# DLRM tower: product stage regrouped by partition quadrant over one two-bank PSUM tensor, second MLP layer split over two banks and two engines, one table fewer through one-hot matmuls, PE warm-up

A Trainium2 kernel in raw Bass, reviewed for correctness before it was run.

## The reference

~~~python
import numpy as np
import jax
import jax.numpy as jnp
def _softmax(x, axis=-1):
    return jax.nn.softmax(x, axis=axis)
def _gelu(x):
    return jax.nn.gelu(x, approximate=True)
def _silu(x):
    return jax.nn.silu(x)
def _sigmoid(x):
    return jax.nn.sigmoid(x)
def _layernorm(x, axis=-1, eps=1e-05):
    m = jnp.mean(x, axis=axis, keepdims=True)
    v = jnp.var(x, axis=axis, keepdims=True)
    return (x - m) / jnp.sqrt(v + eps)
def _scatter_add(tgt, idx, src, axis=0):
    return tgt.at[idx].add(src)
def _segment_sum(src, seg, n):
    return jax.ops.segment_sum(src, seg, n)
kernel_name = 'mk_dlrm_tower_d1_rec_r8_e1dac8'
def setup_inputs(seed: int=0):
    np.random.seed(seed)
    _w = jnp.asarray
    def _rec_inputs():
        import jax
        import jax.numpy as jnp
        _tk = jax.random.key(seed)
        ids = jnp.stack([jax.random.randint(jax.random.fold_in(_tk, 200 + f), (512,), 0, v, jnp.int32) for f, v in enumerate([1000, 1000, 125000, 12500, 1250, 1250, 1000, 1000, 1000, 1000, 1250, 1000, 1250, 1000, 1000, 1250, 12500, 1000, 12500, 1000, 12500, 1250, 1000, 1250, 1250, 1000])], axis=1)
        tbl_0 = 0.05 * jax.random.normal(jax.random.fold_in(_tk, 500 + 0), (1000, 128), jnp.float32)
        tbl_1 = 0.05 * jax.random.normal(jax.random.fold_in(_tk, 500 + 1), (1000, 128), jnp.float32)
        tbl_2 = 0.05 * jax.random.normal(jax.random.fold_in(_tk, 500 + 2), (125000, 128), jnp.float32)
        tbl_3 = 0.05 * jax.random.normal(jax.random.fold_in(_tk, 500 + 3), (12500, 128), jnp.float32)
        tbl_4 = 0.05 * jax.random.normal(jax.random.fold_in(_tk, 500 + 4), (1250, 128), jnp.float32)
        tbl_5 = 0.05 * jax.random.normal(jax.random.fold_in(_tk, 500 + 5), (1250, 128), jnp.float32)
        tbl_6 = 0.05 * jax.random.normal(jax.random.fold_in(_tk, 500 + 6), (1000, 128), jnp.float32)
        tbl_7 = 0.05 * jax.random.normal(jax.random.fold_in(_tk, 500 + 7), (1000, 128), jnp.float32)
        tbl_8 = 0.05 * jax.random.normal(jax.random.fold_in(_tk, 500 + 8), (1000, 128), jnp.float32)
        tbl_9 = 0.05 * jax.random.normal(jax.random.fold_in(_tk, 500 + 9), (1000, 128), jnp.float32)
        tbl_10 = 0.05 * jax.random.normal(jax.random.fold_in(_tk, 500 + 10), (1250, 128), jnp.float32)
        tbl_11 = 0.05 * jax.random.normal(jax.random.fold_in(_tk, 500 + 11), (1000, 128), jnp.float32)
        tbl_12 = 0.05 * jax.random.normal(jax.random.fold_in(_tk, 500 + 12), (1250, 128), jnp.float32)
        tbl_13 = 0.05 * jax.random.normal(jax.random.fold_in(_tk, 500 + 13), (1000, 128), jnp.float32)
        tbl_14 = 0.05 * jax.random.normal(jax.random.fold_in(_tk, 500 + 14), (1000, 128), jnp.float32)
        tbl_15 = 0.05 * jax.random.normal(jax.random.fold_in(_tk, 500 + 15), (1250, 128), jnp.float32)
        tbl_16 = 0.05 * jax.random.normal(jax.random.fold_in(_tk, 500 + 16), (12500, 128), jnp.float32)
        tbl_17 = 0.05 * jax.random.normal(jax.random.fold_in(_tk, 500 + 17), (1000, 128), jnp.float32)
        tbl_18 = 0.05 * jax.random.normal(jax.random.fold_in(_tk, 500 + 18), (12500, 128), jnp.float32)
        tbl_19 = 0.05 * jax.random.normal(jax.random.fold_in(_tk, 500 + 19), (1000, 128), jnp.float32)
        tbl_20 = 0.05 * jax.random.normal(jax.random.fold_in(_tk, 500 + 20), (12500, 128), jnp.float32)
        tbl_21 = 0.05 * jax.random.normal(jax.random.fold_in(_tk, 500 + 21), (1250, 128), jnp.float32)
        tbl_22 = 0.05 * jax.random.normal(jax.random.fold_in(_tk, 500 + 22), (1000, 128), jnp.float32)
        tbl_23 = 0.05 * jax.random.normal(jax.random.fold_in(_tk, 500 + 23), (1250, 128), jnp.float32)
        tbl_24 = 0.05 * jax.random.normal(jax.random.fold_in(_tk, 500 + 24), (1250, 128), jnp.float32)
        tbl_25 = 0.05 * jax.random.normal(jax.random.fold_in(_tk, 500 + 25), (1000, 128), jnp.float32)
        _rk = jax.random.fold_in(_tk, 7)
        r_dense = -0.000520686 + 1.00062 * jax.random.normal(jax.random.fold_in(_rk, 101), (512, 128), jnp.float32)
        W_top1 = 0.0456912 * jax.random.normal(jax.random.fold_in(_tk, 801), (479, 512), jnp.float32)
        W_top2 = 0.0441942 * jax.random.normal(jax.random.fold_in(_tk, 802), (512, 256), jnp.float32)
        W_top3 = 0.0625 * jax.random.normal(jax.random.fold_in(_tk, 803), (256, 1), jnp.float32)
        b_top1 = jnp.zeros((512,), jnp.float32)
        b_top2 = jnp.zeros((256,), jnp.float32)
        return (r_dense, ids, tbl_0, tbl_1, tbl_2, tbl_3, tbl_4, tbl_5, tbl_6, tbl_7, tbl_8, tbl_9, tbl_10, tbl_11, tbl_12, tbl_13, tbl_14, tbl_15, tbl_16, tbl_17, tbl_18, tbl_19, tbl_20, tbl_21, tbl_22, tbl_23, tbl_24, tbl_25, W_top1, b_top1, W_top2, b_top2, W_top3)
    r_dense, ids, tbl_0, tbl_1, tbl_2, tbl_3, tbl_4, tbl_5, tbl_6, tbl_7, tbl_8, tbl_9, tbl_10, tbl_11, tbl_12, tbl_13, tbl_14, tbl_15, tbl_16, tbl_17, tbl_18, tbl_19, tbl_20, tbl_21, tbl_22, tbl_23, tbl_24, tbl_25, W_top1, b_top1, W_top2, b_top2, W_top3 = _rec_inputs()
    def _L0_rec_setup():
        import jax, jax.numpy as jnp
        import numpy as np
        B, NUM_EMBS, D = (2048, 26, 128)
        key = jax.random.key(seed)
        k1, k2 = jax.random.split(key)
        dense = jax.random.normal(k1, (B, D), dtype=jnp.float32)
        embs = jax.random.normal(k2, (B, NUM_EMBS, D), dtype=jnp.float32)
        return {'dense': dense, 'embs': embs}
    _L0_rec_all = _L0_rec_setup()
    _L0_rec_in = {k: v for k, v in _L0_rec_all.items() if k in ()}
    del _L0_rec_all
    return {'r_dense': r_dense, 'ids': ids, 'tbl_0': tbl_0, 'tbl_1': tbl_1, 'tbl_2': tbl_2, 'tbl_3': tbl_3, 'tbl_4': tbl_4, 'tbl_5': tbl_5, 'tbl_6': tbl_6, 'tbl_7': tbl_7, 'tbl_8': tbl_8, 'tbl_9': tbl_9, 'tbl_10': tbl_10, 'tbl_11': tbl_11, 'tbl_12': tbl_12, 'tbl_13': tbl_13, 'tbl_14': tbl_14, 'tbl_15': tbl_15, 'tbl_16': tbl_16, 'tbl_17': tbl_17, 'tbl_18': tbl_18, 'tbl_19': tbl_19, 'tbl_20': tbl_20, 'tbl_21': tbl_21, 'tbl_22': tbl_22, 'tbl_23': tbl_23, 'tbl_24': tbl_24, 'tbl_25': tbl_25, 'W_top1': W_top1, 'b_top1': b_top1, 'W_top2': W_top2, 'b_top2': b_top2, 'W_top3': W_top3}
def reference(r_dense, ids, tbl_0, tbl_1, tbl_2, tbl_3, tbl_4, tbl_5, tbl_6, tbl_7, tbl_8, tbl_9, tbl_10, tbl_11, tbl_12, tbl_13, tbl_14, tbl_15, tbl_16, tbl_17, tbl_18, tbl_19, tbl_20, tbl_21, tbl_22, tbl_23, tbl_24, tbl_25, W_top1, b_top1, W_top2, b_top2, W_top3):
    import jax
    import jax.numpy as jnp
    def _L0_rec_ref(dense, embs):
        import jax, jax.numpy as jnp
        import numpy as np
        B, NUM_EMBS, D = (2048, 26, 128)
        T = jnp.concatenate([dense[:, None, :], embs], axis=1)
        N = T.shape[1]
        Z = jnp.einsum('bnd,bmd->bnm', T, T)
        iu0, iu1 = jnp.triu_indices(N, k=1)
        return Z[:, iu0, iu1]
    e = jnp.stack([tbl_0[ids[:, 0]], tbl_1[ids[:, 1]], tbl_2[ids[:, 2]], tbl_3[ids[:, 3]], tbl_4[ids[:, 4]], tbl_5[ids[:, 5]], tbl_6[ids[:, 6]], tbl_7[ids[:, 7]], tbl_8[ids[:, 8]], tbl_9[ids[:, 9]], tbl_10[ids[:, 10]], tbl_11[ids[:, 11]], tbl_12[ids[:, 12]], tbl_13[ids[:, 13]], tbl_14[ids[:, 14]], tbl_15[ids[:, 15]], tbl_16[ids[:, 16]], tbl_17[ids[:, 17]], tbl_18[ids[:, 18]], tbl_19[ids[:, 19]], tbl_20[ids[:, 20]], tbl_21[ids[:, 21]], tbl_22[ids[:, 22]], tbl_23[ids[:, 23]], tbl_24[ids[:, 24]], tbl_25[ids[:, 25]]], axis=1)
    z = _L0_rec_ref(r_dense, e)
    z = z.reshape(z.shape[0], -1)
    h = jnp.concatenate([z, r_dense], axis=1)
    h = jnp.maximum(h @ W_top1 + b_top1, 0.0)
    h = jnp.maximum(h @ W_top2 + b_top2, 0.0)
    y = h @ W_top3
    return y
_drawn_inputs = setup_inputs
def setup_inputs(seed=0):
    import zlib
    import numpy as np
    out = dict(_drawn_inputs(seed))
    spreads = {'b_top1': (0.0, 0.1), 'b_top2': (0.0, 0.1)}
    factors = {}
    for name, (base, spread) in spreads.items():
        noise = np.random.default_rng([zlib.crc32(name.encode()), seed]).standard_normal(out[name].shape)
        drawn = base * np.exp(spread * noise) if base else spread * noise
        out[name] = jnp.asarray(drawn.astype(out[name].dtype))
    for name, factor in factors.items():
        out[name] = (out[name] * factor).astype(out[name].dtype)
    return out
~~~

## The kernel before

This version passed the check below.

~~~python
from contextlib import ExitStack
import concourse.bass as bass
from concourse import mybir
F32 = mybir.dt.float32
F32R = mybir.dt.float32r
I32 = mybir.dt.int32
ALU = mybir.AluOpType
ACT = mybir.ActivationFunctionType
P = 128
B = 512
D = 128
NT = B // P
NF = 26
NH = 9
NL = NF - NH
HR = 8
NV = NF + 1
QP = 32
Q = P // QP
NG = P // Q
NPAIR = NV // 2
NPLACE = NPAIR + 1
NJ = -(-NPLACE // Q)
N1, N2 = 512, 256
C1, C2 = N1 // P, N2 // P
TC = 4
HA = 1
HD = HR - HA
RING = 6
RAW = 4
BATCH = 16
NB = NG // BATCH
def fold():
    odd, where = set(), {}
    for k in range(NPLACE):
        for i in range(NV):
            if k == NPAIR:
                j = NV - 1
            elif i == NV - 1:
                continue
            elif i // 2 == k:
                if i == 2 * k:
                    continue
                j = 2 * k
            else:
                j = 2 * k + (i % 2 if i // 2 > k else 1 - i % 2)
            if i == j:
                continue
            if k < NPAIR and j % 2:
                odd.add((k, i))
            assert (min(i, j), max(i, j)) not in where
            where[min(i, j), max(i, j)] = (k, i)
    assert len(where) == NV * (NV - 1) // 2
    return odd, where
def build(nc, ids, ids_small, row_of, take_odd, dense, small, tables, w1z, w1d, b1, w2, b2, w3, out):
    chunks = [list(range(f, min(f + TC, NL))) for f in range(0, NL, TC)]
    NC = len(chunks)
    PS = small[0].shape[0] // HR
    with ExitStack() as ctx:
        def sb(name, shape, dt=F32):
            return ctx.enter_context(nc.sbuf_tensor(name, shape, dt))
        def ps(name, shape):
            return ctx.enter_context(nc.psum_tensor(name, shape, F32))
        def sem(name):
            return ctx.enter_context(nc.semaphore(name))
        idx = sb("idx", [P, NT, NL], I32)
        ids_all = sb("ids_all", [PS, NH, B], I32)
        row_s = sb("row_s", [PS, 2, HR])
        ident = sb("ident", [P, P])
        dn = sb("dn", [P, NT, D])
        rows = sb("rows", [P, NT, NL, D])
        high = sb("high", [PS, 2, HR, D], F32R)
        low = sb("low", [PS, 2, HR, D], F32R)
        hot = sb("hot", [PS, RING, B], F32R)
        hot_a = sb("hot_a", [PS, 2, B], F32R)
        away = sb("away", [PS, 2, B])
        vec = sb("vec", [P, NT, P, NV])
        dnT = sb("dnT", [P, B])
        zT = sb("zT", [P, NT, NJ, P])
        odd_s = sb("odd_s", [P, NJ], I32)
        h1 = sb("h1", [P, C1, P])
        h2 = sb("h2", [P, C2, P])
        y = sb("y", [1, B])
        w1z_s = sb("w1z_s", [P, NJ, N1])
        w1d_s = sb("w1d_s", [P, N1])
        w2_s = sb("w2_s", [P, C1, N2])
        w3_s = sb("w3_s", [P, C2])
        b1_s = sb("b1_s", [P, C1])
        b2_s = sb("b2_s", [P, C2])
        pT = [ps(f"pT{i}", [P, TC, P]) for i in range(2)]
        pZ = [ps(f"pZ{i}", [P, BATCH, QP]) for i in range(3)]
        pH = [ps(f"pH{i}", [P, 4, P]) for i in range(2)]
        pG = ps("pG", [P, 4, P])
        def raw(o):
            return rows[0:PS, NT - 2 + o // 2 % 2, HR * (o % 2):HR * (o % 2 + 1), :]
        def pick(o):
            return pZ[o % 3].rearrange("p a b -> p (a b)")
        ids_in = sem("ids_in")
        ids_0_in = sem("ids_0_in")
        ids_all_in = sem("ids_all_in")
        row_in = sem("row_in")
        raw_in = [sem(f"raw_in{i}") for i in range(RAW)]
        high_done = sem("high_done")
        low_done = sem("low_done")
        hot_done = sem("hot_done")
        away_done = sem("away_done")
        hot_a_done = sem("hot_a_done")
        picked = sem("picked")
        pick_kept = sem("pick_kept")
        dense_in = sem("dense_in")
        w1_in = sem("w1_in")
        small_in = sem("small_in")
        got = [[sem(f"got{t}_{c}") for c in range(NC)] for t in range(NT)]
        id_zero = sem("id_zero")
        id_done = sem("id_done")
        odd_in = sem("odd_in")
        cleared = sem("cleared")
        turned = sem("turned")
        kept = [sem("kept_dve"), sem("kept_act")]
        dotted = sem("dotted")
        even_done = sem("even_done")
        spread = sem("spread")
        sum1 = sem("sum1")
        act1 = [sem("act1_dve"), sem("act1_act")]
        sum2 = sem("sum2")
        act2 = sem("act2")
        sum3 = sem("sum3")
        y_done = sem("y_done")
        stored = sem("stored")
        def bank_of(t, c):
            return 1 + t * NC + c
        def copier(n):
            return 1 if n <= NC else n % 2
        def copies_by(e, n):
            return sum(copier(m) == e for m in range(n + 1))
        def between(t, n):
            return [c for c in range(NC) if min(c, 4) == n] if t + 1 < NT else []
        def early(o):
            return [c for c in range(NC) if min(c + 1, NH - 1) == o]
        block = ctx.enter_context(nc.Block())
        @block.sync
        def _(sp):
            sp.dma_start(idx[:, :, :], ids).then_inc(ids_in, 16)
            sp.dma_start(ids_all[:, 0:1, :], ids_small[:, 0:1, :].broadcast_to([PS, 1, B])).then_inc(ids_0_in, 16)
            sp.dma_start(odd_s[:, :], take_odd).then_inc(odd_in, 16)
            sp.dma_start(dn[:, :, :], dense.rearrange("(t p) d -> p t d", p=P)).then_inc(dense_in, 16)
            for o in range(1, NH):
                if o >= RAW:
                    sp.wait_ge(low_done, o - RAW + 1)
                sp.dma_start(raw(o), small[o].rearrange("(p r) d -> p r d", r=HR)).then_inc(raw_in[o % RAW], 16)
                if o == 1:
                    sp.dma_start(ids_all[:, 1:NH, :],
                                 ids_small[:, 1:NH, :].broadcast_to([PS, NH - 1, B])).then_inc(ids_all_in, 16)
            sp.dma_start(w1z_s[:, :, :], w1z).then_inc(w1_in, 16)
            sp.dma_start(w1d_s[:, :], w1d).then_inc(w1_in, 16)
            sp.dma_start(w2_s[:, :, :], w2.rearrange("(k p) n -> p k n", p=P)).then_inc(small_in, 16)
            sp.dma_start(w3_s[:, :], w3).then_inc(small_in, 16)
            sp.dma_start(b1_s[:, :], b1).then_inc(small_in, 16)
            sp.dma_start(b2_s[:, :], b2).then_inc(small_in, 16)
            sp.wait_ge(y_done, NT)
            sp.dma_start(out, y[:, :]).then_inc(stored, 16)
            sp.wait_ge(stored, 16)
        @block.gpsimd
        def _(pool):
            pool.memset(ident[:, :], 1.0).then_inc(id_zero, 1)
            pool.wait_ge(id_zero, 1)
            pool.affine_select(out=ident[:, :], in_=ident[:, :], compare_op=ALU.is_equal, fill=0.0, base=0,
                               pattern=[[-1, P]], channel_multiplier=1).then_inc(id_done, 1)
            pool.wait_ge(ids_in, 16)
            for t in range(NT):
                if t == NT - 2:
                    pool.wait_ge(low_done, NH)
                for c in range(NC):
                    for f in chunks[c]:
                        pool.indirect_dma_start(
                            rows[:, t, f, :], None, tables[f],
                            bass.IndirectOffsetOnAxis(ap=idx[:, t, f:f + 1], axis=0)).then_inc(got[t][c], 16)
        @block.tensor
        def _(pe):
            def turn(t, c):
                n = bank_of(t, c)
                pe.wait_ge(got[t][c], 16 * len(chunks[c]))
                if n >= 2:
                    e = copier(n - 2)
                    pe.wait_ge(kept[e], copies_by(e, n - 2))
                for k, f in enumerate(chunks[c]):
                    last = pe.transpose(pT[n % 2][:, k, :], rows[:, t, f, :], ident[:, :])
                last.then_inc(turned, 1)
            def pick_rows(o):
                if o >= 3:
                    pe.wait_ge(pick_kept, o - 2)
                pe.wait_ge(low_done, o + 1)
                for k in range(HR):
                    if k < HD:
                        pe.wait_ge(hot_done, o * HD + k + 1)
                        block = hot[:, (o * HD + k) % RING, :]
                    else:
                        pe.wait_ge(hot_a_done, o * HA + k - HD + 1)
                        block = hot_a[:, (o * HA + k - HD) % 2, :]
                    for part in (high, low):
                        last = pe.matmul(pick(o), part[:, o % 2, k, :], block,
                                         start=(k == 0 and part is high), stop=(k == HR - 1 and part is low))
                    last.then_inc(picked, 1)
            def dots(t, b):
                m = t * NB + b
                if b == 0:
                    for e in range(2):
                        pe.wait_ge(kept[e], copies_by(e, bank_of(t, NC - 1)))
                if m == 0:
                    pe.wait_ge(pick_kept, NH)
                if m >= 3:
                    pe.wait_ge(spread, m - 2)
                for g in range(BATCH):
                    for q in range(Q):
                        v = vec[:, t, q * NG + b * BATCH + g, :]
                        last = pe.matmul(pZ[m % 3][QP * q:QP * q + NV, g, 0:NV], v, v, start=True, stop=True)
                last.then_inc(dotted, 1)
            def layer1_dense(t):
                if t == 0:
                    pe.wait_ge(w1_in, 32)
                else:
                    for e in range(2):
                        pe.wait_ge(act1[e], t)
                for n in range(C1):
                    pe.matmul(pH[n // 2][:, n % 2, :], w1d_s[:, n * P:(n + 1) * P], dnT[:, t * P:(t + 1) * P],
                              start=(n % 2 == 0), stop=False, skip_group_check=True)
            def layer1(t, n):
                if n == 0:
                    pe.wait_ge(spread, (t + 1) * NB)
                for j in range(NJ):
                    last = pe.matmul(pH[n // 2][:, n % 2, :], w1z_s[:, j, n * P:(n + 1) * P], zT[:, t, j, :],
                                     start=False, stop=(j == NJ - 1), skip_group_check=True)
                if n % 2:
                    last.then_inc(sum1, 1)
            def layer2(t):
                if t == 0:
                    pe.wait_ge(small_in, 64)
                else:
                    pe.wait_ge(y_done, t)
                for n in range(C2):
                    for k in range(C1):
                        if n == 0 and k % 2 == 0:
                            pe.wait_ge(act1[k // 2], t + 1)
                        last = pe.matmul(pG[:, n, :], w2_s[:, k, n * P:(n + 1) * P], h1[:, k, :],
                                         start=(k == 0), stop=(k == C1 - 1), skip_group_check=True)
                last.then_inc(sum2, 1)
            def layer3(t):
                pe.wait_ge(act2, t + 1)
                for k in range(C2):
                    last = pe.matmul(pG[0:1, C2, :], w3_s[:, k:k + 1], h2[:, k, :],
                                     start=(k == 0), stop=(k == C2 - 1), skip_group_check=True)
                last.then_inc(sum3, 1)
            pe.wait_ge(id_done, 1)
            pe.wait_ge(dense_in, 16)
            for t in range(NT):
                last = pe.transpose(pT[0][:, t, :], dn[:, t, :], ident[:, :])
            last.then_inc(turned, 1)
            for o in range(NH):
                pick_rows(o)
                for c in early(o):
                    turn(0, c)
            for t in range(NT):
                dots(t, 0)
                for c in between(t, 0):
                    turn(t + 1, c)
                dots(t, 1)
                layer1_dense(t)
                if t:
                    layer2(t - 1)
                for c in between(t, 1):
                    turn(t + 1, c)
                for n in range(C1):
                    layer1(t, n)
                    if t and n == 1:
                        layer3(t - 1)
                    if n < C1 - 1:
                        for c in between(t, n + 2):
                            turn(t + 1, c)
            layer2(NT - 1)
            layer3(NT - 1)
        def batch_part(t, b, q, g, odd):
            w = len(range(g, NPAIR if odd else NPLACE, Q))
            c = 2 * g + odd
            at = q * NG + b * BATCH
            to = zT[QP * g:QP * g + NV, t, 0:w, at:at + BATCH]
            of = pZ[(t * NB + b) % 3][QP * q:QP * q + NV, :, c:c + 2 * Q * (w - 1) + 1:2 * Q]
            mask = odd_s[QP * g:QP * g + NV, 0:w].unsqueeze(2).broadcast_to([NV, w, BATCH])
            return to, mask, of.rearrange("p b j -> p j b")
        def places(t, c):
            s, w = 1 + NH + c * TC, len(chunks[c])
            return vec[:, t, :, s:s + w], pT[bank_of(t, c) % 2][:, 0:w, :].rearrange("p s b -> p b s")
        @block.vector
        def _(dve):
            def keep(t, c):
                n = bank_of(t, c)
                if copier(n) == 0:
                    dve.wait_ge(turned, n + 1)
                    to, of = places(t, c)
                    dve.tensor_copy(to, of).then_inc(kept[0], 1)
            def split_low(o):
                dve.wait_ge(high_done, o + 1)
                if o >= 2:
                    dve.wait_ge(picked, (o - 1) * HR)
                dve.tensor_tensor(low[:, o % 2, :, :], raw(o), high[:, o % 2, :, :].bitcast(F32),
                                  ALU.subtract).then_inc(low_done, 1)
            def spread_odd(t, b):
                m = t * NB + b
                if m == 0:
                    dve.wait_ge(odd_in, 16)
                for q in range(Q):
                    dve.wait_ge(even_done, m * Q + q + 1)
                    for g in range(Q):
                        to, mask, of = batch_part(t, b, q, g, 1)
                        last = dve.copy_predicated(to, mask, of)
                last.then_inc(spread, 1)
            def relu1(t):
                if t == 0:
                    dve.wait_ge(small_in, 64)
                dve.wait_ge(sum1, 2 * t + 1)
                for k in range(2):
                    last = dve.tensor_scalar(h1[:, k, :], pH[0][:, k, :], b1_s[:, k:k + 1], 0.0, ALU.add, ALU.max)
                last.then_inc(act1[0], 1)
            def relu2(t):
                dve.wait_ge(sum2, t + 1)
                for k in range(C2):
                    last = dve.tensor_scalar(h2[:, k, :], pG[:, k, :], b2_s[:, k:k + 1], 0.0, ALU.add, ALU.max)
                last.then_inc(act2, 1)
            def keep_y(t):
                dve.wait_ge(sum3, t + 1)
                dve.tensor_copy(y[:, t * P:(t + 1) * P], pG[0:1, C2, :]).then_inc(y_done, 1)
            dve.wait_ge(row_in, 16)
            dve.wait_ge(ids_0_in, 16)
            for o in range(NH):
                if o == 1:
                    dve.wait_ge(ids_all_in, 16)
                for k in range(HD):
                    if k == HD // 2:
                        split_low(o)
                    n = o * HD + k
                    if n >= RING:
                        before = n - RING
                        dve.wait_ge(picked, before // HD * HR + before % HD + 1)
                    dve.tensor_scalar(hot[:, n % RING, :], ids_all[:, o, :], row_s[:, 0, k:k + 1], None,
                                      ALU.is_equal).then_inc(hot_done, 1)
            for t in range(NT):
                spread_odd(t, 0)
                for c in between(t, 0):
                    keep(t + 1, c)
                spread_odd(t, 1)
                if t:
                    relu2(t - 1)
                for c in between(t, 1):
                    keep(t + 1, c)
                for n in range(C1):
                    if n == 1:
                        relu1(t)
                        if t:
                            keep_y(t - 1)
                    if n < C1 - 1:
                        for c in between(t, n + 2):
                            keep(t + 1, c)
            relu2(NT - 1)
            keep_y(NT - 1)
        @block.scalar
        def _(act):
            def copy(to, of):
                return act.activation(to, of, ACT.Copy)
            def keep(t, c):
                n = bank_of(t, c)
                if copier(n) == 1:
                    act.wait_ge(turned, n + 1)
                    copy(*places(t, c)).then_inc(kept[1], 1)
            def split_high(o):
                act.wait_ge(raw_in[o % RAW], 16 * (o // RAW + 1))
                if o >= 2:
                    act.wait_ge(picked, (o - 1) * HR)
                copy(high[:, o % 2, :, :], raw(o)).then_inc(high_done, 1)
            def one_hot(o):
                for k in range(HA):
                    n = o * HA + k
                    if n >= 2:
                        act.wait_ge(picked, (n - 2) // HA * HR + HD + (n - 2) % HA + 1)
                    act.activation(away[:, n % 2, :], ids_all[:, o, :], ACT.Abs,
                                   bias=row_s[:, 1, HD + k:HD + k + 1]).then_inc(away_done, 1)
                    act.wait_ge(away_done, n + 1)
                    act.activation(hot_a[:, n % 2, :], away[:, n % 2, :], ACT.Relu, bias=1.0,
                                   scale=-1.0).then_inc(hot_a_done, 1)
            def spread_even(t, b):
                m = t * NB + b
                act.wait_ge(dotted, m + 1)
                for q in range(Q):
                    for g in range(Q):
                        to, _, of = batch_part(t, b, q, g, 0)
                        last = copy(to, of)
                    last.then_inc(even_done, 1)
            def relu1(t):
                act.wait_ge(sum1, 2 * t + 2)
                for k in range(2):
                    last = act.activation(h1[:, 2 + k, :], pH[1][:, k, :], ACT.Relu, bias=b1_s[:, 2 + k:3 + k])
                last.then_inc(act1[1], 1)
            def clear(t):
                act.activation(zT[:, t, :, :], ident[:, :].unsqueeze(1).broadcast_to([P, NJ, P]), ACT.Copy,
                               scale=0.0).then_inc(cleared, 1)
            act.dma_start(raw(0), small[0].rearrange("(p r) d -> p r d", r=HR)).then_inc(raw_in[0], 16)
            act.dma_start(row_s[:, :, :], row_of).then_inc(row_in, 16)
            act.wait_ge(id_done, 1)
            clear(0)
            split_high(0)
            act.wait_ge(row_in, 16)
            act.wait_ge(ids_0_in, 16)
            one_hot(0)
            act.wait_ge(turned, 1)
            copy(dnT[:, :], pT[0][:, :, :].rearrange("p t b -> p (t b)"))
            copy(vec[:, :, :, 0], pT[0][:, :, :]).then_inc(kept[1], 1)
            split_high(1)
            act.wait_ge(ids_all_in, 16)
            for o in range(NH):
                if o + 1 < NH:
                    one_hot(o + 1)
                act.wait_ge(picked, (o + 1) * HR)
                copy(vec[:, :, :, 1 + o], pick(o).rearrange("p (t b) -> p t b", t=NT)).then_inc(pick_kept, 1)
                if o + 2 < NH:
                    split_high(o + 2)
                for c in early(o):
                    keep(0, c)
                if 1 <= o < NT:
                    clear(o)
            act.wait_ge(cleared, NT)
            for t in range(NT):
                spread_even(t, 0)
                for c in between(t, 0):
                    keep(t + 1, c)
                spread_even(t, 1)
                for c in between(t, 1):
                    keep(t + 1, c)
                for n in range(C1):
                    if n == 3:
                        if t == 0:
                            act.wait_ge(small_in, 64)
                        relu1(t)
                    if n < C1 - 1:
                        for c in between(t, n + 2):
                            keep(t + 1, c)
def kernel(**inputs):
    import numpy as np
    import concourse.bacc as bacc
    from concourse.bass_utils import run_bass_kernel_spmd as run
    order = sorted(range(NF), key=lambda f: inputs[f"tbl_{f}"].shape[0])
    small, large = sorted(order[:NH]), sorted(order[NH:])
    assert len({inputs[f"tbl_{f}"].shape[0] for f in small}) == 1
    ps = inputs[f"tbl_{small[0]}"].shape[0] // HR
    x = {k: np.ascontiguousarray(v) for k, v in inputs.items()}
    w = x["W_top1"]
    npair = NV * (NV - 1) // 2
    slot = [0] + [1 + (small + large).index(f) for f in range(NF)]
    odd, where = fold()
    w1z = np.zeros((P, NJ, N1), w.dtype)
    r = 0
    for i in range(NV):
        for j in range(i + 1, NV):
            k, row = where[min(slot[i], slot[j]), max(slot[i], slot[j])]
            w1z[QP * (k % Q) + row, k // Q] = w[r]
            r += 1
    take_odd = np.zeros((P, NJ), np.int32)
    for k, row in odd:
        take_odd[QP * (k % Q) + row, k // Q] = 1
    row_of = np.arange(ps * HR, dtype=np.float32).reshape(ps, HR)
    arrays = {
        "ids": np.ascontiguousarray(x["ids"][:, large].reshape(NT, P, NL).transpose(1, 0, 2)),
        "ids_small": np.ascontiguousarray(x["ids"][:, small].T)[None],
        "take_odd": take_odd,
        "row_of": np.stack([row_of, -row_of], axis=1),
        "dense": x["r_dense"],
        "w1z": w1z,
        "w1d": np.ascontiguousarray(w[npair:]),
        "b1": np.ascontiguousarray(x["b_top1"].reshape(C1, P).T),
        "w2": x["W_top2"],
        "b2": np.ascontiguousarray(x["b_top2"].reshape(C2, P).T),
        "w3": np.ascontiguousarray(x["W_top3"].reshape(C2, P).T),
    }
    for f in range(NF):
        arrays[f"tbl_{f}"] = x[f"tbl_{f}"]
    nc = bacc.Bacc("TRN2", target_bir_lowering=False, num_devices=1)
    ap = {k: nc.dram_tensor(k, a.shape, mybir.dt.from_np(a.dtype), kind="ExternalInput").ap()
          for k, a in arrays.items()}
    out = nc.dram_tensor("out", (B, 1), F32, kind="ExternalOutput").ap()
    build(nc, ap["ids"], ap["ids_small"], ap["row_of"], ap["take_odd"], ap["dense"], [ap[f"tbl_{f}"] for f in small],
          [ap[f"tbl_{f}"] for f in large], ap["w1z"], ap["w1d"], ap["b1"],
          ap["w2"], ap["b2"], ap["w3"], out.rearrange("b o -> o b"))
    return run(nc, [arrays], core_ids=[0]).results[0]["out"]
~~~

## The change

The product buffer becomes one two-bank tensor, and each 32-partition quadrant is handed from TensorE to ScalarE to VectorE as soon as its 32 samples are done, so the three engines overlap inside one sample tile. Layer 2 walks its contraction outermost, so it starts on the first finished quarter of `h1`. Its two outputs sit in separate banks, one for VectorE's ReLU and one for ScalarE's. Eight instead of nine tables go through the one-hot matmul, the dense part of layer 1 moves ahead of the dot products, and ten dummy matmuls keep the PE busy until the dense rows arrive.

~~~diff
--- before.py
+++ after.py
@@ -10,9 +10,9 @@
 B = 512
 D = 128
 NT = B // P
 NF = 26
-NH = 9
+NH = 8
 NL = NF - NH
 HR = 8
 NV = NF + 1
 QP = 32
@@ -27,10 +27,9 @@
 HA = 1
 HD = HR - HA
 RING = 6
 RAW = 4
-BATCH = 16
-NB = NG // BATCH
+WARM = 10
 def fold():
     odd, where = set(), {}
     for k in range(NPLACE):
         for i in range(NV):
@@ -87,15 +86,16 @@
         w3_s = sb("w3_s", [P, C2])
         b1_s = sb("b1_s", [P, C1])
         b2_s = sb("b2_s", [P, C2])
         pT = [ps(f"pT{i}", [P, TC, P]) for i in range(2)]
-        pZ = [ps(f"pZ{i}", [P, BATCH, QP]) for i in range(3)]
+        pZ = ps("pZ", [P, NG, QP])
         pH = [ps(f"pH{i}", [P, 4, P]) for i in range(2)]
-        pG = ps("pG", [P, 4, P])
+        pG = [ps(f"pG{i}", [P, 4, P]) for i in range(2)]
         def raw(o):
             return rows[0:PS, NT - 2 + o // 2 % 2, HR * (o % 2):HR * (o % 2 + 1), :]
         def pick(o):
-            return pZ[o % 3].rearrange("p a b -> p (a b)")
+            banks = [pZ[:, 0:NG // 2, :], pZ[:, NG // 2:NG, :], pG[1]]
+            return banks[o % 3].rearrange("p a b -> p (a b)")
         ids_in = sem("ids_in")
         ids_0_in = sem("ids_0_in")
         ids_all_in = sem("ids_all_in")
         row_in = sem("row_in")
@@ -122,9 +122,9 @@
         spread = sem("spread")
         sum1 = sem("sum1")
         act1 = [sem("act1_dve"), sem("act1_act")]
         sum2 = sem("sum2")
-        act2 = sem("act2")
+        act2 = [sem("act2_dve"), sem("act2_act")]
         sum3 = sem("sum3")
         y_done = sem("y_done")
         stored = sem("stored")
         def bank_of(t, c):
@@ -133,9 +133,9 @@
             return 1 if n <= NC else n % 2
         def copies_by(e, n):
             return sum(copier(m) == e for m in range(n + 1))
         def between(t, n):
-            return [c for c in range(NC) if min(c, 4) == n] if t + 1 < NT else []
+            return [c for c in range(NC) if min(c, C1) == n] if t + 1 < NT else []
         def early(o):
             return [c for c in range(NC) if min(c + 1, NH - 1) == o]
         block = ctx.enter_context(nc.Block())
         @block.sync
@@ -200,34 +200,32 @@
                     for part in (high, low):
                         last = pe.matmul(pick(o), part[:, o % 2, k, :], block,
                                          start=(k == 0 and part is high), stop=(k == HR - 1 and part is low))
                     last.then_inc(picked, 1)
-            def dots(t, b):
-                m = t * NB + b
-                if b == 0:
+            def dots(t, q):
+                if q == 0:
                     for e in range(2):
                         pe.wait_ge(kept[e], copies_by(e, bank_of(t, NC - 1)))
-                if m == 0:
-                    pe.wait_ge(pick_kept, NH)
-                if m >= 3:
-                    pe.wait_ge(spread, m - 2)
-                for g in range(BATCH):
-                    for q in range(Q):
-                        v = vec[:, t, q * NG + b * BATCH + g, :]
-                        last = pe.matmul(pZ[m % 3][QP * q:QP * q + NV, g, 0:NV], v, v, start=True, stop=True)
+                    if t == 0:
+                        pe.wait_ge(pick_kept, NH)
+                if t:
+                    pe.wait_ge(spread, (t - 1) * Q + q + 1)
+                for g in range(NG):
+                    v = vec[:, t, q * NG + g, :]
+                    last = pe.matmul(pZ[QP * q:QP * q + NV, g, 0:NV], v, v, start=True, stop=True)
                 last.then_inc(dotted, 1)
             def layer1_dense(t):
                 if t == 0:
                     pe.wait_ge(w1_in, 32)
                 else:
                     for e in range(2):
-                        pe.wait_ge(act1[e], t)
+                        pe.wait_ge(act1[e], 2 * t)
                 for n in range(C1):
                     pe.matmul(pH[n // 2][:, n % 2, :], w1d_s[:, n * P:(n + 1) * P], dnT[:, t * P:(t + 1) * P],
                               start=(n % 2 == 0), stop=False, skip_group_check=True)
             def layer1(t, n):
                 if n == 0:
-                    pe.wait_ge(spread, (t + 1) * NB)
+                    pe.wait_ge(spread, (t + 1) * Q)
                 for j in range(NJ):
                     last = pe.matmul(pH[n // 2][:, n % 2, :], w1z_s[:, j, n * P:(n + 1) * P], zT[:, t, j, :],
                                      start=False, stop=(j == NJ - 1), skip_group_check=True)
                 if n % 2:
@@ -235,23 +233,26 @@
             def layer2(t):
                 if t == 0:
                     pe.wait_ge(small_in, 64)
                 else:
+                    pe.wait_ge(act2[1], t)
                     pe.wait_ge(y_done, t)
-                for n in range(C2):
-                    for k in range(C1):
-                        if n == 0 and k % 2 == 0:
-                            pe.wait_ge(act1[k // 2], t + 1)
-                        last = pe.matmul(pG[:, n, :], w2_s[:, k, n * P:(n + 1) * P], h1[:, k, :],
-                                         start=(k == 0), stop=(k == C1 - 1), skip_group_check=True)
-                last.then_inc(sum2, 1)
+                for k in range(C1):
+                    pe.wait_ge(act1[k // 2], 2 * t + k % 2 + 1)
+                    for n in range(C2):
+                        last = pe.matmul(pG[n][:, 0, :], w2_s[:, k, n * P:(n + 1) * P], h1[:, k, :],
+                                         start=(k == 0), stop=(k == C1 - 1))
+                        if k == C1 - 1:
+                            last.then_inc(sum2, 1)
             def layer3(t):
-                pe.wait_ge(act2, t + 1)
                 for k in range(C2):
-                    last = pe.matmul(pG[0:1, C2, :], w3_s[:, k:k + 1], h2[:, k, :],
-                                     start=(k == 0), stop=(k == C2 - 1), skip_group_check=True)
+                    pe.wait_ge(act2[k], t + 1)
+                    last = pe.matmul(pG[0][0:1, 1, :], w3_s[:, k:k + 1], h2[:, k, :],
+                                     start=(k == 0), stop=(k == C2 - 1))
                 last.then_inc(sum3, 1)
             pe.wait_ge(id_done, 1)
+            for n in range(WARM):
+                pe.matmul(pT[0][:, 0, :], ident[:, :], ident[:, :], start=True, stop=True)
             pe.wait_ge(dense_in, 16)
             for t in range(NT):
                 last = pe.transpose(pT[0][:, t, :], dn[:, t, :], ident[:, :])
             last.then_inc(turned, 1)
@@ -259,33 +260,29 @@
                 pick_rows(o)
                 for c in early(o):
                     turn(0, c)
             for t in range(NT):
-                dots(t, 0)
-                for c in between(t, 0):
-                    turn(t + 1, c)
-                dots(t, 1)
                 layer1_dense(t)
+                for q in range(Q):
+                    dots(t, q)
                 if t:
-                    layer2(t - 1)
-                for c in between(t, 1):
-                    turn(t + 1, c)
+                    layer3(t - 1)
                 for n in range(C1):
+                    for c in between(t, n):
+                        turn(t + 1, c)
                     layer1(t, n)
-                    if t and n == 1:
-                        layer3(t - 1)
-                    if n < C1 - 1:
-                        for c in between(t, n + 2):
-                            turn(t + 1, c)
+                if t + 1 < NT:
+                    layer2(t)
+                    for c in between(t, C1):
+                        turn(t + 1, c)
             layer2(NT - 1)
             layer3(NT - 1)
-        def batch_part(t, b, q, g, odd):
+        def product_part(t, q, g, odd):
             w = len(range(g, NPAIR if odd else NPLACE, Q))
             c = 2 * g + odd
-            at = q * NG + b * BATCH
-            to = zT[QP * g:QP * g + NV, t, 0:w, at:at + BATCH]
-            of = pZ[(t * NB + b) % 3][QP * q:QP * q + NV, :, c:c + 2 * Q * (w - 1) + 1:2 * Q]
-            mask = odd_s[QP * g:QP * g + NV, 0:w].unsqueeze(2).broadcast_to([NV, w, BATCH])
+            to = zT[QP * g:QP * g + NV, t, 0:w, q * NG:(q + 1) * NG]
+            of = pZ[QP * q:QP * q + NV, :, c:c + 2 * Q * (w - 1) + 1:2 * Q]
+            mask = odd_s[QP * g:QP * g + NV, 0:w].unsqueeze(2).broadcast_to([NV, w, NG])
             return to, mask, of.rearrange("p b j -> p j b")
         def places(t, c):
             s, w = 1 + NH + c * TC, len(chunks[c])
             return vec[:, t, :, s:s + w], pT[bank_of(t, c) % 2][:, 0:w, :].rearrange("p s b -> p b s")
@@ -302,33 +299,30 @@
                 if o >= 2:
                     dve.wait_ge(picked, (o - 1) * HR)
                 dve.tensor_tensor(low[:, o % 2, :, :], raw(o), high[:, o % 2, :, :].bitcast(F32),
                                   ALU.subtract).then_inc(low_done, 1)
-            def spread_odd(t, b):
-                m = t * NB + b
-                if m == 0:
+            def spread_odd(t):
+                if t == 0:
                     dve.wait_ge(odd_in, 16)
                 for q in range(Q):
-                    dve.wait_ge(even_done, m * Q + q + 1)
+                    dve.wait_ge(even_done, t * Q + q + 1)
                     for g in range(Q):
-                        to, mask, of = batch_part(t, b, q, g, 1)
-                        last = dve.copy_predicated(to, mask, of)
-                last.then_inc(spread, 1)
+                        last = dve.copy_predicated(*product_part(t, q, g, 1))
+                    last.then_inc(spread, 1)
             def relu1(t):
                 if t == 0:
                     dve.wait_ge(small_in, 64)
                 dve.wait_ge(sum1, 2 * t + 1)
                 for k in range(2):
-                    last = dve.tensor_scalar(h1[:, k, :], pH[0][:, k, :], b1_s[:, k:k + 1], 0.0, ALU.add, ALU.max)
-                last.then_inc(act1[0], 1)
+                    dve.tensor_scalar(h1[:, k, :], pH[0][:, k, :], b1_s[:, k:k + 1], 0.0, ALU.add,
+                                      ALU.max).then_inc(act1[0], 1)
             def relu2(t):
-                dve.wait_ge(sum2, t + 1)
-                for k in range(C2):
-                    last = dve.tensor_scalar(h2[:, k, :], pG[:, k, :], b2_s[:, k:k + 1], 0.0, ALU.add, ALU.max)
-                last.then_inc(act2, 1)
+                dve.wait_ge(sum2, 2 * t + 1)
+                dve.tensor_scalar(h2[:, 0, :], pG[0][:, 0, :], b2_s[:, 0:1], 0.0, ALU.add,
+                                  ALU.max).then_inc(act2[0], 1)
             def keep_y(t):
                 dve.wait_ge(sum3, t + 1)
-                dve.tensor_copy(y[:, t * P:(t + 1) * P], pG[0:1, C2, :]).then_inc(y_done, 1)
+                dve.tensor_copy(y[:, t * P:(t + 1) * P], pG[0][0:1, 1, :]).then_inc(y_done, 1)
             dve.wait_ge(row_in, 16)
             dve.wait_ge(ids_0_in, 16)
             for o in range(NH):
                 if o == 1:
@@ -342,25 +336,19 @@
                         dve.wait_ge(picked, before // HD * HR + before % HD + 1)
                     dve.tensor_scalar(hot[:, n % RING, :], ids_all[:, o, :], row_s[:, 0, k:k + 1], None,
                                       ALU.is_equal).then_inc(hot_done, 1)
             for t in range(NT):
-                spread_odd(t, 0)
-                for c in between(t, 0):
-                    keep(t + 1, c)
-                spread_odd(t, 1)
+                spread_odd(t)
                 if t:
-                    relu2(t - 1)
-                for c in between(t, 1):
-                    keep(t + 1, c)
+                    keep_y(t - 1)
                 for n in range(C1):
+                    for c in between(t, n):
+                        keep(t + 1, c)
                     if n == 1:
                         relu1(t)
-                        if t:
-                            keep_y(t - 1)
-                    if n < C1 - 1:
-                        for c in between(t, n + 2):
-                            keep(t + 1, c)
-            relu2(NT - 1)
+                relu2(t)
+                for c in between(t, C1):
+                    keep(t + 1, c)
             keep_y(NT - 1)
         @block.scalar
         def _(act):
             def copy(to, of):
@@ -384,21 +372,23 @@
                                    bias=row_s[:, 1, HD + k:HD + k + 1]).then_inc(away_done, 1)
                     act.wait_ge(away_done, n + 1)
                     act.activation(hot_a[:, n % 2, :], away[:, n % 2, :], ACT.Relu, bias=1.0,
                                    scale=-1.0).then_inc(hot_a_done, 1)
-            def spread_even(t, b):
-                m = t * NB + b
-                act.wait_ge(dotted, m + 1)
+            def spread_even(t):
                 for q in range(Q):
+                    act.wait_ge(dotted, t * Q + q + 1)
                     for g in range(Q):
-                        to, _, of = batch_part(t, b, q, g, 0)
+                        to, _, of = product_part(t, q, g, 0)
                         last = copy(to, of)
                     last.then_inc(even_done, 1)
             def relu1(t):
                 act.wait_ge(sum1, 2 * t + 2)
                 for k in range(2):
-                    last = act.activation(h1[:, 2 + k, :], pH[1][:, k, :], ACT.Relu, bias=b1_s[:, 2 + k:3 + k])
-                last.then_inc(act1[1], 1)
+                    act.activation(h1[:, 2 + k, :], pH[1][:, k, :], ACT.Relu,
+                                   bias=b1_s[:, 2 + k:3 + k]).then_inc(act1[1], 1)
+            def relu2(t):
+                act.wait_ge(sum2, 2 * t + 2)
+                act.activation(h2[:, 1, :], pG[1][:, 0, :], ACT.Relu, bias=b2_s[:, 1:2]).then_inc(act2[1], 1)
             def clear(t):
                 act.activation(zT[:, t, :, :], ident[:, :].unsqueeze(1).broadcast_to([P, NJ, P]), ACT.Copy,
                                scale=0.0).then_inc(cleared, 1)
             act.dma_start(raw(0), small[0].rearrange("(p r) d -> p r d", r=HR)).then_inc(raw_in[0], 16)
@@ -426,22 +416,18 @@
                 if 1 <= o < NT:
                     clear(o)
             act.wait_ge(cleared, NT)
             for t in range(NT):
-                spread_even(t, 0)
-                for c in between(t, 0):
+                spread_even(t)
+                for n in range(C1):
+                    for c in between(t, n):
+                        keep(t + 1, c)
+                if t == 0:
+                    act.wait_ge(small_in, 64)
+                relu1(t)
+                relu2(t)
+                for c in between(t, C1):
                     keep(t + 1, c)
-                spread_even(t, 1)
-                for c in between(t, 1):
-                    keep(t + 1, c)
-                for n in range(C1):
-                    if n == 3:
-                        if t == 0:
-                            act.wait_ge(small_in, 64)
-                        relu1(t)
-                    if n < C1 - 1:
-                        for c in between(t, n + 2):
-                            keep(t + 1, c)
 def kernel(**inputs):
     import numpy as np
     import concourse.bacc as bacc
     from concourse.bass_utils import run_bass_kernel_spmd as run
~~~

## The check

The check is the build for the chip, then a run in the instruction-level simulator with its race detector on. The run must end, and the outputs must be finite and agree with the reference within bounds. The ways it can end:

A. it passes
B. a data race: two accesses to the same memory (SBUF, PSUM or DRAM) that nothing orders, a PSUM bank conflict among them
C. a semaphore race: a wait that different increments can meet, or an increment or clear that is not ordered with a wait and can change what the wait sees
D. deadlock or hang: instructions wait on each other for ever, whether the build finds the cycle, the simulator stops, or the run times out
E. NaN or inf turns up in an output or on the way
F. wrong values: finite, but they differ from the reference by more than the check allows
G. a read of memory that was never written or still holds another tile's data, or an access out of bounds
H. the build refuses the kernel: no space, an operand or instruction that the hardware rules do not allow, or a check of the builder such as low-precision accumulation
I. the chip stops the program with an error

## The review, before the run

**Space.** PSUM holds `pT` 2 banks, `pZ` 128×32×32 fp32 = 4 KiB = 2, `pH` 2 and `pG` 2. That is exactly 8, with `pZ` starting on a bank. Each dot output is 27 columns inside one 32-column slot, so none straddles the boundary. SBUF is about 177 KB per partition: `rows` grows 2 KiB and `ids_all` shrinks 2 KiB.

**NH = 8.** NL = 18 gives chunks 4,4,4,4,2, so NC stays 5. The last chunk fills slots 25 and 26 of 27. Thirteen tables have 1000 rows, so the equal-size assert holds. `raw(o)` uses features 0..15 of 18, and the gather into tiles 2 and 3 still waits `low_done, NH`.

**pick banks.** `pick(o)` uses both halves of `pZ` and `pG[1]`. Reuse at o≥3 waits `pick_kept, o - 2`. The first dot waits `pick_kept, NH`, and `layer2(0)` comes later on the same engine, so `pG[1]` is free.

**dnT.** `layer1_dense(0)` now precedes the `kept` waits in `dots`. `turn(0,1)` has bank number 2 and already waited `kept[1] >= copies_by(1, 0)` = 1. That increment sits on the ScalarE copy after the one that fills `dnT`, so the read is ordered.

**pZ.**
- `dots(t,q)` writes quadrant q and raises `dotted` to 4t+q+1, which `spread_even` waits for.
- `even_done` reaches 4t+q+1 and VectorE waits for that.
- `spread` rises once per quadrant. The rewrite waits `(t - 1) * Q + q + 1`, and `layer1(t,0)` waits 4(t+1).
- Sample q·32+g goes to `zT` column q·32+g. The highest column read is 2+8·3 = 26, which was written.

**Least trust: engines sharing the pZ banks.** TensorE can write quadrant q+1 while ScalarE reads quadrant q and VectorE reads q−1 of the same banks. Every access stays within partitions 32q..32q+26. The Trainium skill's PSUM page puts both the collision and the `first_mm` clear at bank × quadrant, and measured different quadrants as clean. The old kernel already let ScalarE and VectorE read different quadrants of one bank at once. It never let TensorE write beside a reader, so a detector working by whole bank would object here. One read also spans two banks, which the skill's advanced-details page allows on trn2.

**pH.** Both `act1` semaphores rise by 2 per tile. `layer1_dense(t)` waits 2t on each. The start on the even half clears the bank, and the odd half overwrites as before.

**pG and h2.** Two accumulation groups are open at once, but in different banks, so neither start clears the other's bits.
- `sum2` is 2t+1 when `pG[0]` is done and 2t+2 when `pG[1]` is done, matching the two `relu2` waits.
- `layer3` writes `pG[0][0:1, 1, :]` only after `act2[0]`, so VectorE has finished reading that bank.
- `layer2(t)` waits `act2[1] >= t` and `y_done >= t`.
- `h1` and `h2` are rewritten only after `sum1` or `sum2` of the new tile, which follow the previous tile's layers 2 and 3 in PE order.

**Deadlock.** Per tile the PE runs dense, dots, layer 3 of t−1, then turns and layer 1, layer 2, and the last turn.
- VectorE runs `spread_odd`, `keep_y(t-1)`, keeps with `relu1` at n = 1, `relu2`, and the last keep.
- ScalarE runs `spread_even`, keeps 0..3, `relu1`, `relu2`, and the last keep.
- `turn(t+1,4)` needs the copy of chunk 2, which precedes both `relu2` calls.
- `layer2(t)` needs `keep_y(t-1)`, fed by `layer3(t-1)` earlier in the same PE trip.
- The last tile has no turns, and its layers 2 and 3 run once after the loop. No cycle appears.

**Warm-up.** The dummy matmuls follow `id_done` and write `pT[0]`. The dense transposes overwrite it on the same engine before `turned` rises.

**Numerics.** The arithmetic is unchanged, and one more table is gathered exactly. Unused `zT` rows are cleared and meet zero weights.

Chances: A 71%, B 14%, C 2%, D 3%, E 1%, F 3%, G 2%, H 3%, I 1%.

Forecast: A

## The result

The version passed the check.

## Why

The check shows only that this version passes. No run with a part left out is shown, so what follows is read from the code.

**`pZ`.** Nothing orders `dots(t, q+1)` against ScalarE reading quadrant q or VectorE reading an earlier one, all in the same two banks. They differ in partitions: TensorE writes `pZ[QP * q:QP * q + NV, g, 0:NV]`, and both readers take `pZ[QP * q:QP * q + NV, :, ...]` for a finished q. The Trainium skill's PSUM page sets the collision, and the region that a start clears, at bank × 32-partition quadrant.

Inside one quadrant the chain is `dotted` to 4t+q+1, then `even_done` to 4t+q+1, then `spread`. `layer1(t, 0)` waits `(t + 1) * Q`, four raises per tile. In the first tile, a count of two could have released it with half the quadrants missing from `zT` (not run).

The rewrite in the next tile is held twice. `dots` waits `(t - 1) * Q + q + 1`, and the PE has already passed `layer1(t-1, 0)`, which waited for 4t. So the overlap stays inside one tile.

**`pG` in layer 2.** With k outermost, two accumulation groups are open at once. They sit in `pG[0]` and `pG[1]`, so each `start=(k == 0)` clears bits in its own bank only. In one shared bank, the start for n=1 would have cleared the bits of n=0, and the matmul with k=1 would have overwritten the k=0 part (not run).

Each output raises `sum2` at its last k: 2t+1 for `pG[0]`, 2t+2 for `pG[1]`. One raise after both loops would have left ScalarE waiting for 2 with the count at 1 in the first tile (not run).

**`pG` in layer 3.** The result goes to `pG[0][0:1, 1, :]`, after `act2[0]` says VectorE has read that bank. Placed in `pG[1]`, the k=0 matmul could have written beside ScalarE's read in the same quadrant, since of the two `act2` semaphores only `act2[0]` has been waited for by then (not run). The next `layer2` waits `y_done` at t before it starts `pG[0]` again.

**`pick(o)`.** The third pick bank is `pG[1]`. `dots(0, 0)` waits `pick_kept, NH`, and `layer2(0)` follows it on the PE, so both `pZ` and `pG[1]` are drained before reuse.

**`dnT`.** `layer1_dense(0)` now precedes the `kept` waits in `dots` and itself waits only `w1_in`. The order comes from further up: `turn(0, 1)` has number 2 and waits `kept[1]` at 1, raised by the ScalarE copy after the one that fills `dnT`. `pick_rows(3)` also waits for a later ScalarE copy. The line itself does not state this dependence.

**Progress.** The last turn of a trip, `turn(t+1, 4)`, needs the copy of chunk 2, which VectorE or ScalarE makes before its `relu2(t)`. `layer2(t)` needs `keep_y(t-1)`, whose `layer3(t-1)` comes earlier in PE order.

The evidence does not settle whether the detector compares quadrants or bytes; both accept this kernel. It does not show how far the engines really overlapped, nor whether the change saves time.

## On a chip

The pass leaves open how silicon takes TensorE writing one quadrant while ScalarE and VectorE read two others of the same bank. The Trainium skill's PSUM page measured pairs of engines on different quadrants of a bank as clean on trn2; three at once is not among the cases printed there.

## The review in hindsight

The forecast was right. What decided it was naming the shared `pZ` banks as the least trusted place and then settling them by partition range: "Every access stays within partitions 32q..32q+26", together with the bank × quadrant rule. The remaining doubt was kept as 14% for B, tied to a detector that would work by whole bank.

The step on `dnT` was also well done. It noticed that `layer1_dense(0)` had moved ahead of the `kept` waits and found the earlier wait in `turn(0,1)` that still covers the read.

One conclusion was left undrawn. For `pZ` it printed the wait in `dots` and the wait in `layer1` side by side. `layer1(t-1, 0)` had already waited for all four `spread` raises of that tile on the same engine, so no overlap across tiles was possible; the review did not say so.

## What to carry to other kernels

When a PSUM handover is cut finer than a bank, check that every concurrent access lies in its own 32-partition quadrant, and count the semaphore raises again at the new grain. When a reduction loop is moved outermost, check every output group open at the same time: a start clears the bits of its whole bank in the quadrants it writes, those of another open group there included. When a block of work is moved ahead of a wait, list every buffer it reads or writes and find the earlier wait on the same engine that still covers each one.
